# A change to a kernel

A Trainium2 kernel in Tile. Each change is traced through the code before it is run; then its result is given, and at the end why.

## The inputs

From the reference program:

~~~python
kernel_name = 'mk_conv_preact_d4_conv_nhwc96_26d54a'
~~~

The reference program's inputs, by name, type and shape:

~~~text
x: float32 [8, 48, 48, 96]
L0_conv_in_proj_w: float32 [384, 96]
L0_conv_conv_w: float32 [192, 1, 3, 3]
L0_conv_conv_b: float32 [192]
L0_conv_x_proj_weight: float32 [4, 38, 192]
L0_conv_dt_projs_weight: float32 [4, 192, 6]
L0_conv_dt_projs_bias: float32 [4, 192]
L0_conv_A_logs: float32 [768, 16]
L0_conv_Ds: float32 [768]
L0_conv_out_norm_w: float32 [192]
L0_conv_out_norm_b: float32 [192]
L0_conv_out_proj_w: float32 [96, 192]
L1_conv_in_proj_w: float32 [384, 96]
L1_conv_conv_w: float32 [192, 1, 3, 3]
L1_conv_conv_b: float32 [192]
L1_conv_x_proj_w: float32 [4, 48, 192]
L1_conv_dt_proj_w: float32 [4, 192, 16]
L1_conv_dt_proj_b: float32 [4, 192]
L1_conv_A_logs: float32 [768, 16]
L1_conv_Ds: float32 [768]
L1_conv_ln_gamma: float32 [192]
L1_conv_ln_beta: float32 [192]
L1_conv_out_proj_w: float32 [96, 192]
L2_conv_in_proj_w: float32 [384, 96]
L2_conv_conv_w: float32 [192, 1, 3, 3]
L2_conv_conv_b: float32 [192]
L2_conv_x_proj_w: float32 [4, 38, 192]
L2_conv_dt_proj_w: float32 [4, 192, 6]
L2_conv_dt_proj_b: float32 [4, 192]
L2_conv_A_logs: float32 [768, 16]
L2_conv_Ds: float32 [768]
L2_conv_out_norm_g: float32 [192]
L2_conv_out_norm_b: float32 [192]
L2_conv_out_proj_w: float32 [96, 192]
L3_conv_in_proj_w: float32 [96, 384]
L3_conv_conv_w: float32 [192, 1, 3, 3]
L3_conv_conv_b: float32 [192]
L3_conv_x_proj_w: float32 [192, 38]
L3_conv_dt_proj_w: float32 [6, 192]
L3_conv_dt_proj_b: float32 [192]
L3_conv_A_log: float32 [192, 16]
L3_conv_D_skip: float32 [192]
L3_conv_out_proj_w: float32 [192, 96]
L3_conv_ln_g: float32 [192]
L3_conv_ln_b: float32 [192]
~~~

## The kernel

This version passes the check below. Parts that the changes do not touch are left out, as marked.

~~~python
from contextlib import ExitStack
import concourse.bass as bass
import concourse.tile as tile
from concourse import mybir
from concourse._compat import with_exitstack
F32 = mybir.dt.float32
BF16 = mybir.dt.bfloat16
AF = mybir.ActivationFunctionType
ALU = mybir.AluOpType
ENGINES = (
    mybir.EngineType.PE, mybir.EngineType.DVE, mybir.EngineType.Activation,
    mybir.EngineType.Pool, mybir.EngineType.SP,
)
P = 128
NB, H, W, DM = 8, 48, 48, 96
L = H * W
DIN = 192
NS = 16
NLAYER = 4
NPAIR = NB // 2
RANKS = (6, 16, 6, 6)
GROUP = 3
GN_EPS = 1e-5
LN_EPS = 1e-5
DECAY_EPS = 1e-12
LOG_ZERO = -104.0
EDGE = 4 * W
QUAD = 4
PAIRED = NS // 2
ROWS = 10
CHUNKS = [(r * W, min(ROWS, H - r) * W) for r in range(0, H, ROWS)]
NCH = len(CHUNKS)
BANK = 512
SCAN = 16 * W
SCANS = [(s, min(SCAN, L - s)) for s in range(0, L, SCAN)]
EROWS = 3
ECHUNKS = [(r * W, min(EROWS, H - r) * W) for r in range(0, H, EROWS)]
C_CONVW, C_CONVB, C_DTB, C_ALOG, C_D, C_G, C_B = 0, 9, 10, 14, 78, 82, 83
NPAR = 84
def nx(rank):
    return 2 * rank + 4 * NS
def weight_columns(rank):
    o, at = {}, 0
    for name, n in (
        ("inw", 2 * DIN),
        ("xp", 2 * 2 * nx(rank)),
        ("dtw", 4 * DIN),
        ("outw", 2 * DM),
        ("par", 2 * NPAR),
    ):
        o[name] = (at, at + n)
        at += n
    return o, at
@with_exitstack
def ss2d_layers_kernel(ctx: ExitStack, tc: tile.TileContext, x_in, consts, weights, out):
    nc = tc.nc
    cpool = ctx.enter_context(tc.tile_pool(name="const", bufs=1))
    wpool = ctx.enter_context(tc.tile_pool(name="w", bufs=2))
    dpool = ctx.enter_context(tc.tile_pool(name="diag", bufs=1))
    upool = ctx.enter_context(tc.tile_pool(name="u", bufs=4))
    ddpool = ctx.enter_context(tc.tile_pool(name="dd", bufs=2))
    ypool = ctx.enter_context(tc.tile_pool(name="y", bufs=1))
    rpool = ctx.enter_context(tc.tile_pool(name="brow", bufs=2))
    cbpool = ctx.enter_context(tc.tile_pool(name="cb", bufs=9))
    bbpool = ctx.enter_context(tc.tile_pool(name="bb", bufs=3))
    apool = ctx.enter_context(tc.tile_pool(name="da", bufs=4))
    capool = ctx.enter_context(tc.tile_pool(name="carry", bufs=2))
    gnpool = ctx.enter_context(tc.tile_pool(name="gn", bufs=3))
    tmp = ctx.enter_context(tc.tile_pool(name="tmp", bufs=3))
    sm1 = ctx.enter_context(tc.tile_pool(name="sm1", bufs=1))
    sm2 = ctx.enter_context(tc.tile_pool(name="sm2", bufs=2))
    dram = ctx.enter_context(tc.tile_pool(name="dram", bufs=2, space=bass.MemoryType.DRAM))
    pacc = ctx.enter_context(tc.tile_pool(name="pacc", bufs=1, space=bass.MemoryType.PSUM))
    pb = ctx.enter_context(tc.tile_pool(name="pb", bufs=2, space=bass.MemoryType.PSUM))
    psum = ctx.enter_context(tc.tile_pool(name="psum", bufs=2, space=bass.MemoryType.PSUM))
    nc.scalar.preload_act_table_set("natural_log_exp_and_others")
    cst = cpool.tile([P, 2 * P + DM], F32, name="cst")
    nc.sync.dma_start(cst, consts)
    ident = cst[:, 0:P]
    mean_w = cst[:, P : 2 * P]
    group_w = cst[0:DM, 2 * P : 2 * P + DM]
    ones = cpool.tile([P, 1], F32, name="ones")
    nc.gpsimd.memset(ones, 1.0)
    minus = cpool.tile([P, 1], F32, name="minus")
    nc.gpsimd.memset(minus, -1.0)
    ln_eps = cpool.tile([P, 1], F32, name="ln_eps")
    nc.gpsimd.memset(ln_eps, LN_EPS)
    gn_eps = cpool.tile([P, 1], F32, name="gn_eps")
    nc.gpsimd.memset(gn_eps, GN_EPS)
    faded = cpool.tile([P, NPAIR * 12], F32, name="faded")
    decay_eps = cpool.tile([P, 1], F32, name="decay_eps")
    nc.gpsimd.memset(decay_eps, DECAY_EPS)
    PARTS = 3
    NR = PARTS * NS
    pick = cpool.tile([2 * NR, 2, NS], BF16, name="pick")
    sel = cpool.tile([P, 2, NS], F32, name="sel")
# ... lines 97 to 105 left out
    unit = cpool.tile([P, 64], BF16, name="unit")
    nc.gpsimd.memset(unit, 0.0)
    nc.gpsimd.memset(unit[0:1], 1.0)
    unit_row = cpool.tile([P, 1], BF16, name="unit_row")
    nc.gpsimd.memset(unit_row, 1.0)
    twin = cpool.tile([P, 64], F32, name="twin")
    nc.vector.tensor_add(twin, ident[:, 0:64], ident[:, 64:P])
    mine = cpool.tile([P, 2], F32, name="mine")
# ... lines 114 to 116 left out
    off = cpool.tile([P, P], F32, name="off")
    nc.scalar.activation(off, mean_w, AF.Copy, scale=-1.0)
    off_2 = cpool.tile([P, 2, P], F32, name="off_2")
    off_22 = cpool.tile([P, P], F32, name="off_22")
# ... lines 121 to 123 left out
    centre = cpool.tile([P, P], F32, name="centre")
    nc.vector.tensor_add(centre, ident, off)
    centre_22 = cpool.tile([P, P], F32, name="centre_22")
    nc.vector.tensor_add(centre_22, ident, off_22)
    nc.scalar.activation(less, ident, AF.Copy, scale=-1.0)
    minus_group = cpool.tile([DM, DM], F32, name="minus_group")
    nc.scalar.activation(minus_group, group_w, AF.Copy, scale=-1.0)
    class Layer:
        def __init__(self, l):
            self.l = l
            self.rank = r = RANKS[l]
            self.nx = nx(r)
            cols, n = weight_columns(r)
            wt = wpool.tile([P, n], F32, name=f"w_{l}", tag="w")
            nc.sync.dma_start(wt, weights[l])
            part = {k: wt[:, a:b] for k, (a, b) in cols.items()}
            self.inw = part["inw"][0:DM]
            self.xp = part["xp"].rearrange("p (t f m) -> p t f m", t=2, f=2)
            self.dtw = part["dtw"].rearrange("p (k d) -> p k d", k=4)
            self.outw = part["outw"].rearrange("p (t c) -> p t c", t=2)
            self.par = part["par"].rearrange("p (t c) -> p t c", t=2)
            self.diag = None
        def derive(self):
            l = self.l
            self.outw_2 = wpool.tile([P, 2, DM], F32, name=f"outw2_{l}", tag="outw2")
# ... lines 149 to 153 left out
            self.a = wpool.tile([P, 2, 4 * NS], F32, name=f"a_{l}", tag="a")
# ... lines 155 to 157 left out
            self.a2 = wpool.tile([P, 2, 2, 4, PAIRED], F32, name=f"a2_{l}", tag="a2")
            a = self.a.rearrange("p t (k n) -> p t k n", n=NS)
            for g in range(2):
                for h in range(2):
                    for t in range(2):
                        nc.sync.dma_start(
                            self.a2[64 * h : 64 * h + 64, t, g],
                            a[64 * g : 64 * g + 64, t, :, PAIRED * h : PAIRED * h + PAIRED],
                        )
            yield
            self.amax = wpool.tile([P, 2, 4], F32, name=f"amax_{l}", tag="amax")
# ... lines 169 to 172 left out
            self.dsum = wpool.tile([P, 2], F32, name=f"dsum_{l}", tag="dsum")
# ... lines 174 to 177 left out
            self.skip = wpool.tile([P, 2, P], F32, name=f"skip_{l}", tag="skip")
# ... lines 179 to 182 left out
            self.diag = dpool.tile([P, 2, 9, P], F32, name=f"diag_{self.l}", tag="diag")
# ... lines 184 to 191 left out
        def column(self, t, c):
            return self.par[:, int(t == 2), c : c + 1]
# ... lines 194 to 196 left out
    def x_store(l, p):
        if (l, p) not in xs:
            xs[l, p] = dram.tile([2, DM, L], F32, name=f"xs_{l}_{p}", tag=f"xs{p}")
        return xs[l, p]
    def silu(o, i, **kw):
        with tc.issue_after(nc.scalar.activation(o, i, AF.Silu, **kw).ins):
            nc.scalar.preload_act_table_set("natural_log_exp_and_others")
    def bank():
        return psum.tile([P, BANK], F32, name="ps", tag="ps")
    def ends(z):
        return z.rearrange("... (a m) -> ... a m", m=EDGE)[..., 0 : L // EDGE : L // EDGE - 1, :]
    place = {"tiles": 3}
    GATED, READY = "gated", "ready"
    def prologue(l, p, short=False, first=False):
        ly = layers[l]
        gn = gnpool.tile([DM, 2, 2], F32, name=f"gn_{l}_{p}", tag="gn")
        xd = dram.tile([2, 2, ly.nx, L], F32, name=f"xd_{l}_{p}", tag=f"xd{ly.rank}")
        xb = dram.tile([2, 2, PARTS, 2, NS, L], BF16, name=f"xb_{l}_{p}", tag="xb")
        u = [None, None, None]
        state[l, p] = {"gn": gn, "xd": xd, "xb": xb, "u": u}
        src = x_store(l, p)
        def padded(name):
            pad = tmp.tile([P, H + 2, W + 2], F32, name=name, tag="tmp")
            nc.gpsimd.memset(pad[:, 0 : H + 2 : H + 1, :], 0.0)
            nc.gpsimd.memset(pad[:, 1 : H + 1, 0 : W + 2 : W + 1], 0.0)
            return pad
        def convolve(pad, t):
            while place["tiles"] < t and not first:
                yield GATED
            u[t] = upool.tile([P, L], F32, name=f"u_{l}_{p}_{t}", tag="u")
            for c0, m in CHUNKS:
                r0, nr = c0 // W, m // W
                ps = bank()
# ... lines 230 to 250 left out
        for b in range(2):
            x = tmp.tile([DM, L], F32, name=f"x_{l}_{p}_{b}", tag="tmp")
            if l == 0:
                loaded = []
                def load(c0, m):
                    ld = sm2.tile([P, 4, DM], F32, name="ld", tag="ld")
                    nc.sync.dma_start(
                        ld[: m // 4],
                        x_in[2 * p + b, c0 : c0 + m, :].rearrange("(q j) c -> q j c", j=4),
                    )
                    loaded.append(ld)
                load(*CHUNKS[0])
                load(*CHUNKS[1])
                for _ in range(3):
                    yield
                for i, (c0, m) in enumerate(CHUNKS):
                    q, ld = m // 4, loaded[i]
                    ps = bank()
                    for j in range(4):
                        nc.tensor.transpose(
                            ps[0:DM, j * q : (j + 1) * q], ld[:q, j, :], ident[:q, :q]
                        )
                    yield True
                    nc.scalar.copy(
                        x[:, c0 : c0 + m].rearrange("c (q j) -> c j q", j=4),
                        ps[0:DM, :m].rearrange("c (j q) -> c j q", j=4),
                    )
                    if i + 2 < NCH:
                        load(*CHUNKS[i + 2])
                    yield
                nc.sync.dma_start(src[b], x)
            else:
                nc.sync.dma_start(x, src[b])
            for _ in range(4):
                yield
            st = sm1.tile([DM, NCH, 6], F32, name="st", tag="st")
            for i, (c0, m) in enumerate(CHUNKS):
                nc.vector.bn_stats(st[:, i, :], x[:, c0 : c0 + m])
                if i % 2 == 1:
                    yield
            mv = sm1.tile([DM, 2], F32, name="mv", tag="mv")
            nc.vector.bn_aggr(mv, st.rearrange("p a b -> p (a b)"))
            yield
            ps = bank()
            nc.tensor.matmul(ps[0:DM, 0:1], minus_group, mv[:, 0:1], start=True, stop=True)
            yield True
            mg = sm1.tile([DM, 1], F32, name="mg", tag="mg")
            nc.scalar.copy(mg, ps[0:DM, 0:1])
            dv = sm1.tile([DM, 1], F32, name="dv", tag="dv")
            nc.scalar.activation(dv, mv[:, 0:1], AF.Square, bias=mg)
            nc.scalar.activation(dv, dv, AF.Identity, bias=mv[:, 1:2])
            yield
            ps = bank()
            nc.tensor.matmul(ps[0:DM, 0:1], group_w, dv, start=True, stop=True)
            yield True
            scale, shift = gn[:, b, 0:1], gn[:, b, 1:2]
            nc.scalar.activation(scale, ps[0:DM, 0:1], AF.Ln, bias=gn_eps[0:DM])
# ... lines 308 to 312 left out
            q0 = 64 * b
            for c0, m in CHUNKS:
                r0, nr = c0 // W, m // W
                rows = slice(1 + r0, 1 + r0 + nr)
                ps = bank()
                nc.tensor.matmul(
# ... lines 319 to 337 left out
        yield from convolve(pad2, 2)
        def later(i, held, f, *args):
            steps.setdefault(i, []).append((held, f, args))
        def parts_of(o, ph, b, src, dst, rows, m):
            got = {}
            def fetch():
                got["raw"] = raw = sm1.tile([P, L // 4], F32, name="raw", tag="raw")
                for d in range(2):
                    nc.sync.dma_start(raw[rows * d : rows * d + rows, :m], src(d))
            def part_0():
                got["parts"] = parts = sm1.tile([P, PARTS, L // 4], BF16, name="parts", tag="parts")
                nc.scalar.copy(parts[: 2 * rows, 0, :m], got["raw"][: 2 * rows, :m])
            def rest_0():
                raw, at = got["raw"], slice(0, 2 * rows)
                nc.gpsimd.tensor_sub(raw[at, :m], raw[at, :m], got["parts"][at, 0, :m])
            def part_1():
                nc.scalar.copy(got["parts"][: 2 * rows, 1, :m], got["raw"][: 2 * rows, :m])
            def part_2():
                parts, at = got["parts"], slice(0, 2 * rows)
                nc.gpsimd.tensor_sub(parts[at, 2, :m], got["raw"][at, :m], parts[at, 1, :m])
            def store():
                for d in range(2):
                    nc.sync.dma_start(dst(d), got["parts"][rows * d : rows * d + rows, :, :m])
            for i, f in ((0, fetch), (3, part_0), (4, rest_0), (7, part_1), (8, part_2), (11, store)):
                later(o + i, False, f)
        def project(ps, ph, b, half, z, o):
            q = slice(64 * b, 64 * b + 64)
            w = ly.xp[:, 0, ph, :] if half == 0 else ly.xp[q, 1, ph, :]
            z = z(u[b]) if half == 0 else z(u[2])[q]
            nc.tensor.matmul(ps[: ly.nx, o], w, z, start=(half == 0), stop=(half == 1))
        def x_projection(i, ph, b):
            o, got = 15 * i, {}
            def put(ps, c0, m):
                if "xt" not in got:
                    got["xt"] = tmp.tile([ly.nx, L], F32, name=f"xt_{l}_{p}_{ph}_{b}", tag="tmp")
                xt, r0, nr = got["xt"], c0 // W, m // W
                if ph == 0:
                    nc.scalar.copy(xt[:, c0 : c0 + m], ps[: ly.nx, :m])
                else:
                    nc.scalar.copy(
                        xt.rearrange("p (w h) -> p h w", h=H)[:, r0 : r0 + nr, :],
                        ps[: ly.nx, :m].rearrange("p (r w) -> p r w", w=W),
                    )
            def mul(half, c0, m):
                if half == 0:
                    got["ps"] = bank()
                project(got["ps"], ph, b, half, lambda z: z[:, c0 : c0 + m], slice(0, m))
            for j, (c0, m) in enumerate(CHUNKS):
                later(o + 3 * j, True, mul, 0, c0, m)
                later(o + 3 * j + 1, True, mul, 1, c0, m)
                later(o + 3 * j + 2, False, lambda *a: put(got["ps"], *a), c0, m)
            later(o + 15, False, lambda: nc.sync.dma_start(xd[ph, b], got["xt"]))
            row = 2 * ly.rank
            parts_of(
                o + 19, ph, b,
                lambda d: xd[ph, b, row + 2 * NS * d : row + 2 * NS * d + NS, :].rearrange(
                    "n (q m) -> (n q) m", q=4
                ),
                lambda d: xb[ph, b, :, d].rearrange("k n (q m) -> (n q) k m", q=4),
                4 * NS, L // 4,
            )
        def x_projection_of_ends(i, ph, b):
            o, got = 9 * i, {}
            def mul():
                got["ps"] = ps = bank()
                for e in range(2):
                    def end(z):
                        if ph == 0:
                            return z[:, e * (L - EDGE) : e * (L - EDGE) + EDGE]
                        w0 = e * (W - EDGE // H)
                        return z.rearrange("p (h w) -> p w h", w=W)[:, w0 : w0 + EDGE // H, :]
                    for half in range(2):
                        project(ps, ph, b, half, end, slice(e * EDGE, e * EDGE + EDGE))
            def put():
                xt = tmp.tile([ly.nx, 2 * EDGE], F32, name=f"xe_{l}_{p}_{ph}_{b}", tag="tmp")
                nc.scalar.copy(xt, got["ps"][: ly.nx, : 2 * EDGE])
                nc.sync.dma_start(
                    ends(xd[ph, b]), xt.rearrange("n (e m) -> n e m", e=2)
                )
            later(o, True, mul)
            later(o + 1, False, put)
            row = 2 * ly.rank
            def end(d):
                return slice(0, EDGE) if d == 0 else slice(L - EDGE, L)
            parts_of(
                o + 5, ph, b,
                lambda d: xd[ph, b, row + 2 * NS * d : row + 2 * NS * d + NS, end(d)],
                lambda d: xb[ph, b, :, d, :, end(d)].rearrange("k n m -> n k m"),
                NS, EDGE,
            )
        def x_projections(*which):
            for i, (ph, b) in enumerate(which):
                (x_projection_of_ends if short else x_projection)(i, ph, b)
            for i in range(max(steps) + 1):
                held = False
                for holds, f, args in steps.get(i, ()):
                    f(*args)
                    held = held or holds
                yield held
            steps.clear()
# ... lines 438 to 446 left out
    HALF = SCAN // 2
    def load_dt(c):
        r = layers[c.l].rank
        c.dts = sm1.tile([64, SCAN], F32, name="dts", tag="dts")
        for b in c.batches:
            q0 = 32 * b if c.t == 2 else 0
            nc.sync.dma_start(
                c.dts[q0 : q0 + r, : c.m],
                state[c.l, c.p]["xd"][c.ph, b, c.d * r : (c.d + 1) * r, c.c0 : c.c0 + c.m],
            )
    def prepare(c):
        l, p, t, ph, d = c.l, c.p, c.t, c.ph, c.d
        ly, s = layers[l], state[l, p]
        k, r = ph + 2 * d, ly.rank
        dl = ddpool.tile([P, 2, SCAN], F32, name="dl", tag="dl")[:, :, : c.m]
        du = ddpool.tile([P, 2, SCAN], F32, name="du", tag="du")[:, :, : c.m]
# ... lines 463 to 469 left out
        for z in range(0, c.m, HALF):
            m = min(HALF, c.m - z)
            at = slice(z, z + m)
            ps = bank()
            v = ps[:, :m]
            for b in c.batches:
                q0 = 32 * b if t == 2 else 0
                o = ps[64 * b : 64 * b + 64] if t == 2 else ps
                chans = slice(P, DIN) if t == 2 else slice(0, P)
                nc.tensor.matmul(
                    o[:, :m], ly.dtw[q0 : q0 + r, k, chans], dts[q0 : q0 + r, at],
                    start=True, stop=True,
                )
            yield
            e, w1, lg, x = du[:, 0, at], du[:, 1, at], dl[:, 0, at], dl[:, 1, at]
            bias = ly.column(t, C_DTB + k)
            nc.scalar.activation(e, v, AF.Abs, bias=bias)
# ... lines 487 to 493 left out
            for g in range(2):
                nc.tensor.matmul(
                    v[64 * g : 64 * g + 64], unit, unit_row.to_broadcast([P, m]),
                    start=True, stop=False,
                )
            for w, z1 in ((less, w1), (ident, e), (ident, lg), (ident, x)):
                for g in range(2):
                    half = slice(64 * g, 64 * g + 64)
                    nc.tensor.matmul(v[half], w[:, half], z1, start=False, stop=(z1 is x))
                if z1 is e or z1 is x:
                    yield
            def times_u(o):
                if ph == 0:
                    nc.vector.tensor_mul(o, v, u[:, c.c0 + z : c.c0 + z + m])
                    return
                r0 = (c.c0 + z) // H
                nc.vector.tensor_mul(
                    o.rearrange("p (w h) -> p w h", h=H),
                    v.rearrange("p (w h) -> p w h", h=H),
                    u[:, r0 : r0 + m // H, :],
                )
# ... lines 515 to 521 left out
            for g in range(2):
                for h in range(2):
                    nc.scalar.copy(dl[64 * h : 64 * h + 64, g, at], v[64 * g : 64 * g + 64])
            if z + m == c.m:
                if l == NLAYER - 1:
                    c.sum_up()
                c.ready = True
            yield
            times_u(du[:, 0, at])
            yield
            for h in (1, 0):
                nc.scalar.copy(du[64 * h : 64 * h + 64, 1, at], du[64:P, 0, at])
            nc.scalar.copy(du[64:P, 0, at], du[0:64, 0, at])
            if z + m < c.m:
                yield
    def pieces(m):
        return [(z, min(BANK, m - z)) for z in range(0, m, BANK)]
    def spread_rows(o, rows, batches, states):
        for h, (b, n) in enumerate(zip(batches, states)):
            nc.tensor.matmul(
                o[64 * h : 64 * h + 64], pick[:, b, n : n + 1].to_broadcast([2 * NR, 64]), rows,
                start=True, stop=True,
            )
    late_act, late_sums = [], []
    def collected():
        some = bool(late_sums)
        while late_sums:
            late_sums.pop(0)()
        return some
    def catch_up():
        while late_act:
            nc.scalar.copy(*late_act.pop(0))
    class Chunk:
        def __init__(self, l, p, t, ph, d, i, group, turned):
            self.l, self.p, self.t, self.ph, self.d, self.group = l, p, t, ph, d, group
            self.c0, self.m = SCANS[i if d == 0 else len(SCANS) - 1 - i]
            self.first, self.last = i == 0, i == len(SCANS) - 1
            self.turned, self.turns = turned, self.last and d == 0
            self.batches = range(2) if t == 2 else (t,)
            self.brow = self.acc = self.dts = None
            self.ready = False
            self.cb, self.da, self.rq, self.b = {}, {}, {}, {}
        def sum_up(self):
            for g, f in enumerate(self.dl):
                f = f if self.d == 0 else f[:, ::-1]
                nc.vector.tensor_tensor_scan(
                    f, ones.to_broadcast([P, self.m]), f,
                    0.0 if self.first else self.group["sum", g], ALU.mult, ALU.add,
                )
                self.group["sum", g] = z = capool.tile([P, 1], F32, name="sum", tag=f"sum{g}")
                nc.scalar.copy(z, f[:, self.m - 1 : self.m])
        def pooled(self, n):
            return n in (2, 4, 7, 9, 12, 15) and self.l < NLAYER - 1
        def states(self, n):
            return n // 2, n // 2 + PAIRED
        def fetch(self, o, first, n):
            xd = state[self.l, self.p]["xd"]
            b = n % 2 if self.t == 2 else self.t
            for h, i in enumerate(self.states(n)):
                row = 2 * layers[self.l].rank + 2 * NS * self.d + first + i
                nc.sync.dma_start(
                    o[64 * h : 64 * h + 64, : self.m],
                    xd[self.ph, b, row : row + 1, self.c0 : self.c0 + self.m].to_broadcast(
                        [64, self.m]
                    ),
                )
        def load_b(self, n):
            if not self.pooled(n):
                return
            self.b[n] = b = bbpool.tile([P, SCAN], F32, name="bb", tag="bb")
            self.fetch(b, 0, n)
        def weigh(self, n):
            if self.pooled(n):
                b = self.b[n][:, : self.m]
                nc.gpsimd.tensor_mul(b, b, self.du[n % 2])
        def load_rows(self):
            if self.brow is not None:
                return
            self.brow = rpool.tile([2 * NR, SCAN], BF16, name="brow", tag="brow")
            for j, b in enumerate(range(2) if self.t == 2 else (self.t, self.t)):
                nc.sync.dma_start(
                    self.brow[NR * j : NR * j + NR, : self.m],
                    state[self.l, self.p]["xb"][
                        self.ph, b, :, self.d, :, self.c0 : self.c0 + self.m
                    ],
                )
        def load(self, n):
            if n == 0:
                self.load_rows()
            self.cb[n] = cb = cbpool.tile([P, SCAN], F32, name="cb", tag="cb")
            self.fetch(cb, NS, n)
        def decay(self, n):
            if not self.pooled(n):
                self.exp(n, apool.tile([P, SCAN], F32, name="da", tag="da"))
        def exp(self, n, da):
            self.da[n] = da = da[:, : self.m]
            k, i = self.ph + 2 * self.d, n // 2
            nc.scalar.activation(
                da, self.dl[n % 2], AF.Exp,
                scale=layers[self.l].a2[:, int(self.t == 2), n % 2, k, i : i + 1],
            )
        def spread(self, n):
            if self.l == NLAYER - 1:
                self.rq[n] = rq = bbpool.tile([P, SCAN], F32, name="rq", tag="bb")[:, : self.m]
                nc.scalar.activation(rq, self.da[n], AF.Ln, bias=decay_eps)
                nc.scalar.activation(rq, rq, AF.Exp, scale=-1.0)
            if self.pooled(n):
                self.exp(n, pb.tile([P, 2 * BANK], F32, name="b", tag="b"))
                return
            self.b[n] = b = pb.tile([P, 2 * BANK], F32, name="b", tag="b")
# ... lines 632 to 636 left out
        def scan(self, n):
            m = self.m
            way = (lambda z: z) if self.d == 0 else (lambda z: z[:, ::-1])
            carries = self.group["carry"]
            start = 0.0 if self.first else carries[:, n : n + 1]
            da, c = self.da.pop(n), self.cb[n][:, :m]
            b = self.b.pop(n)[:, :m]
            if not self.pooled(n):
                nc.vector.tensor_mul(b, self.du[n % 2], b)
# ... lines 646 to 648 left out
            else:
                h = self.rq.pop(n)
                nc.vector.tensor_mul(b, h, b)
                nc.vector.tensor_tensor_scan(
# ... lines 653 to 656 left out
            if not self.last:
                end = m - 1 if self.d == 0 else 0
                late_act.append((carries[:, n : n + 1], h[:, end : end + 1]))
        def halves(self, z):
            return z.rearrange("p (a m) -> p a m", a=2)
        def y_part(self, y):
            if self.ph == 0:
                return self.halves(y[:, self.c0 : self.c0 + self.m])
            w0, nw = self.c0 // H, self.m // H
            return y.rearrange("p (h w) -> p w h", w=W)[:, w0 : w0 + nw, :].rearrange(
                "p (a w) h -> p a w h", a=2
            )
        def begin_sum(self):
# ... lines 670 to 673 left out
            self.acc = pacc.tile([P, 2, BANK], F32, name="acc", tag="acc")
# ... lines 675 to 678 left out
            for a in range(2):
                for g in range(2):
                    at = slice(64 * g, 64 * g + 64)
                    nc.tensor.matmul(
                        self.acc[at, a, : self.m // 2], w[:, at], self.y_part(z)[:, a],
                        start=True, stop=False,
                    )
        def add_up(self, n):
# ... lines 687 to 690 left out
            pair = n - 1 - (n - 1) % 2
            a = n - 1 - pair
            for g in range(2):
                c = self.halves(self.cb[pair + g][:, : self.m])
                nc.tensor.matmul(
                    self.acc[64 * g : 64 * g + 64, a, : self.m // 2], twin, c[:, a, :],
                    start=False, stop=(pair + 2 == NS and not self.turns),
                )
                if a == 1:
                    del self.cb[pair + g]
            if n == NS and not self.turns:
                late_sums.append(self.collect)
        def collect(self):
            l, p, t, s = self.l, self.p, self.t, state[self.l, self.p]
            if self.ph == self.d == 0 and self.first:
                s["y", t] = ypool.tile([P, L], F32, name=f"y_{l}_{p}_{t}", tag="y")
            acc = self.acc[:, :, : self.m // 2]
            if self.ph == 1:
                acc = acc.rearrange("p a (w h) -> p a w h", h=H)
            nc.scalar.copy(self.y_part(s["y", t]), acc)
            if self.ph == self.d == 1 and self.last:
                if t == 0:
                    s["yd"] = dram.tile([3, P, L], F32, name=f"yd_{l}_{p}", tag="yd")
                nc.sync.dma_start(s["yd"][t], s["y", t])
    class Edge:
        def __init__(self, l, p, t, ph, d):
            self.l, self.p, self.t, self.ph, self.d = l, p, t, ph, d
            self.c0, self.m = 0 if d == 0 else L - EDGE, EDGE
            self.at = slice(self.c0, self.c0 + EDGE)
            self.first, self.last = ph == d == 0, ph == d == 1
            self.batches = range(2) if t == 2 else (t,)
            self.brow = self.acc = self.dts = None
            self.ready = False
            self.cb, self.da, self.rq, self.b = {}, {}, {}, {}
        def sum_up(self):
            f = self.dl[0] if self.d == 0 else self.dl[0][:, ::-1]
            nc.vector.tensor_tensor_scan(
                f, ones.to_broadcast([P, EDGE]), f, 0.0, ALU.mult, ALU.add
            )
            i, k = 12 * self.p + groups.index((self.t, self.ph, self.d)), self.ph + 2 * self.d
            nc.vector.tensor_scalar(
                faded[:, i : i + 1], f[:, EDGE - 1 : EDGE],
                layers[self.l].amax[:, int(self.t == 2), k : k + 1],
                LOG_ZERO, ALU.mult, ALU.is_le,
            )
        @staticmethod
        def quad(z, pitch=EDGE):
            return z[:, : QUAD * pitch].rearrange("p (n m) -> p n m", n=QUAD)[:, :, :EDGE]
        def load_b(self, i):
            pass
        weigh = load_b
        def load(self, i):
            s = state[self.l, self.p]
            if i == 0:
                self.brow = rpool.tile([2 * NR, SCAN], BF16, name="brow", tag="brow")
                for j, b in enumerate(range(2) if self.t == 2 else (self.t, self.t)):
                    nc.sync.dma_start(
                        self.brow[NR * j : NR * j + NR, :EDGE],
                        s["xb"][self.ph, b, :, self.d, :, self.at],
                    )
            row = 2 * layers[self.l].rank + 2 * NS * self.d + NS + QUAD * i
            cb = cbpool.tile([P, SCAN], F32, name="cb", tag="cb")
            self.cb[i] = cb = self.quad(cb)
            for b in self.batches:
                o = cb[64 * b : 64 * b + 64] if self.t == 2 else cb
                rows = s["xd"][self.ph, b, row : row + QUAD, self.at]
                nc.sync.dma_start(
                    o, rows.unsqueeze(0).to_broadcast([64 if self.t == 2 else P, QUAD, EDGE])
                )
        def decay(self, i):
            self.da[i] = da = self.quad(apool.tile([P, SCAN], F32, name="da", tag="da"))
            for j in range(QUAD):
                n = (self.ph + 2 * self.d) * NS + QUAD * i + j
                nc.scalar.activation(
                    da[:, j, :], self.dl[0], AF.Exp,
                    scale=layers[self.l].a[:, int(self.t == 2), n : n + 1],
                )
        def spread(self, i):
            self.rq[i] = rq = self.quad(bbpool.tile([P, SCAN], F32, name="rq", tag="bb"))
            nc.scalar.activation(rq, self.da[i], AF.Ln, bias=decay_eps)
            nc.scalar.activation(rq, rq, AF.Exp, scale=-1.0)
            b = pb.tile([P, 2 * BANK], F32, name="b", tag="b")
            self.b[i] = b = self.quad(b, 2 * BANK // QUAD)
            for j in range(QUAD):
                spread_rows(
                    b[:, j, :], self.brow[:, :EDGE],
                    range(2) if self.t == 2 else (0, 0), [QUAD * i + j] * 2,
                )
        def scan(self, i):
            way = (lambda z: z) if self.d == 0 else (lambda z: z[:, ::-1])
            b, h, c = self.b.pop(i), self.rq.pop(i), self.cb[i]
            nc.vector.tensor_mul(b, self.du[0].unsqueeze(1).to_broadcast([P, QUAD, EDGE]), b)
            nc.vector.tensor_mul(b, h, b)
            for j in range(QUAD):
                nc.vector.tensor_tensor_scan(
                    way(h[:, j, :]), ones.to_broadcast([P, EDGE]), way(b[:, j, :]), 0.0,
                    ALU.mult, ALU.add,
                )
            nc.gpsimd.tensor_mul(c, c, self.da.pop(i))
            nc.gpsimd.tensor_mul(c, c, h)
        def add_up(self, i):
            if i == 0:
                self.acc = pacc.tile([P, 2 * BANK], F32, name="acc", tag="acc")
            c = self.cb.pop(i)
            for j in range(QUAD):
                nc.tensor.matmul(
                    self.acc[:, :EDGE], ident, c[:, j, :],
                    start=(i == j == 0), stop=(QUAD * i + j == NS - 1),
                )
            if QUAD * i + QUAD == NS:
                late_sums.append(self.collect)
        def collect(self):
            l, p, t, s = self.l, self.p, self.t, state[self.l, self.p]
            if self.first:
                s["y", t] = ypool.tile([P, L], F32, name=f"y_{l}_{p}_{t}", tag="y")
# ... lines 806 to 810 left out
            if self.ph == 0:
                v = y[:, self.at]
            else:
                w0 = self.at.start // H
                v = y.rearrange("p (h w) -> p w h", w=W)[:, w0 : w0 + EDGE // H, :]
                acc = acc.rearrange("p (w h) -> p w h", h=H)
            nc.vector.tensor_add(v, v, acc)
            if self.last:
                if t == 0:
                    s["yd"] = dram.tile([3, P, L], F32, name=f"yd_{l}_{p}", tag="yd")
                nc.sync.dma_start(s["yd"][t], y)
    def epilogue(l, p):
        ly, s = layers[l], state[l, p]
        gn, yd, src = s["gn"], s["yd"], x_store(l, p)
        dst = x_store(l + 1, p) if l + 1 < NLAYER else None
        EM = EROWS * W
        def half(b):
            return slice(64 * b, 64 * b + 64)
        def over_channels(ps, z, own, own_2, tiles):
            for t in tiles:
                if t < 2:
                    nc.tensor.matmul(ps[:, t, :], own, z[:, t, :], start=True, stop=False)
                    nc.tensor.matmul(ps[:, t, :], off_2[:, t, :], z[:, 2, :], start=False, stop=True)
                    continue
                for b in range(2):
                    o = ps[half(b), 2, :]
                    nc.tensor.matmul(o, off[:, 0:64], z[:, b, :], start=True, stop=False)
                    nc.tensor.matmul(o, own_2[:, half(b)], z[:, 2, :], start=False, stop=True)
        def three():
            return bank()[:, : 3 * EM].rearrange("p (t m) -> p t m", t=3)
        loaded = {}
        def load(i):
            at = slice(ECHUNKS[i][0], sum(ECHUNKS[i]))
            x = sm2.tile([DM, 2, EM], F32, name="ex", tag="ex")
            nc.sync.dma_start(x, src[:, :, at].rearrange("b c m -> c b m"))
            y = sm2.tile([P, 3, EM], F32, name="ey", tag="ey")
            nc.sync.dma_start(y, yd[:, :, at].rearrange("t p m -> p t m"))
            loaded[i] = x, y
        load(0)
        for _ in range(3):
            yield
        for i, (c0, m) in enumerate(ECHUNKS):
            at = slice(c0, c0 + m)
            x, y = loaded.pop(i)
            ps = three()
            over_channels(ps, y, centre, centre_22, (0, 1))
            yield True
            over_channels(ps, y, centre, centre_22, (2,))
            xn = sm1.tile([DM, 2, EM], F32, name="exn", tag="exn")
# ... lines 860 to 865 left out
            yc = sm1.tile([P, 3, EM], F32, name="eyc", tag="eyc")
# ... lines 867 to 878 left out
            yield
            for t, ts in ((0, slice(0, 2)), (2, slice(2, 3))):
                nc.scalar.activation(
                    yc[:, ts, :], yc[:, ts, :], AF.Identity,
# ... lines 883 to 889 left out
            for b in range(2):
# ... lines 891 to 893 left out
                )
            if i + 1 < len(ECHUNKS):
                load(i + 1)
            yield True
# ... lines 898 to 901 left out
            if dst is not None:
                ps = bank()[0:DM, : 2 * EM].rearrange("p (b m) -> p b m", b=2)
                for b in range(2):
                    nc.tensor.matmul(
                        ps[:, b, :], ident[0:DM, 0:DM], x[:, b, :], start=True, stop=False
                    )
                    nc.tensor.matmul(
                        ps[:, b, :], ly.outw[:, 0, :], yc[:, b, :], start=False, stop=False
                    )
                    nc.tensor.matmul(
                        ps[:, b, :], ly.outw_2[:, b, :], yc[:, 2, :], start=False, stop=True
                    )
                yield True
                nc.scalar.copy(x, ps)
                yield
                nc.sync.dma_start(dst[:, :, at].rearrange("b c m -> c b m"), x)
                continue
            q = m // 2
            ps = bank()[:q, : 4 * DM].rearrange("q (h b c) -> q h b c", h=2, b=2)
            for h in range(2):
                z = slice(h * q, h * q + q)
                for b in range(2):
                    o = ps[:, h, b, :]
                    nc.tensor.matmul(o, x[:, b, z], ident[0:DM, 0:DM], start=True, stop=False)
                    nc.tensor.matmul(o, yc[:, b, z], ly.outw[:, 0, :], start=False, stop=False)
                    nc.tensor.matmul(o, yc[:, 2, z], ly.outw_2[:, b, :], start=False, stop=True)
            yield True
            st = sm2.tile([P, 4, DM], F32, name="eo", tag="ld")
            st = st[:q].rearrange("q (h b) c -> q h b c", h=2)
            nc.scalar.copy(st, ps)
            for b in range(2):
                nc.sync.dma_start(
                    out[2 * p + b, at, :].rearrange("(h q) c -> q h c", h=2), st[:, :, b, :]
                )
            yield
        del state[l, p]
    def drain(g):
        for _ in g:
            pass
    def step(g):
        next(g, None)
    class Side:
        def __init__(self, g=(), total=1):
            self.g, self.total, self.made, self.held = iter(g), total, 0, False
    def side_step(*sides):
        for s in sorted(sides, key=lambda s: (not s.held, s.made / s.total)):
            got = next(s.g, s)
            s.held = got is True
            if got is not s and got is not GATED:
                s.made += 1
                return True
        return False
    marks = []
    def mark():
        marks.append(len(tc._region_blocks()[0].instructions))
    def keep_order(a, b):
        last = {}
        info = mybir.DependencyInfo(mybir.DependencyClass.NoSync, mybir.DependencyReason.DATA)
        for i in tc._region_blocks()[0].instructions[a:b]:
            if i.engine in ENGINES:
                if i.engine in last:
                    tc.add_manual_dep(i, last[i.engine], info, reason="order")
                last[i.engine] = i.name
    groups = [(t, ph, d) for t in range(3) for ph in range(2) for d in range(2)]
    LAG = 2
    LOADS, DECAYS = 3, 2
    def run(pairs, short):
        def units():
            for l, p in pairs:
                for gi, (t, ph, d) in enumerate(groups):
                    if l in short:
                        c = Edge(l, p, t, ph, d)
# ... lines 974 to 976 left out
                    group = {}
                    for i in range(len(SCANS)):
                        c = Chunk(l, p, t, ph, d, i, group, c if d == 1 and i == 0 else None)
                        for n in range(NS):
                            yield (l, p, (gi * len(SCANS) + i) * NS + n), c, n
        def begin(l, p, first=False):
            if l not in layers:
                layers[l] = Layer(l)
            return prologue(l, p, l in short, first)
        todo = list(units())
        def rest_of_sum(k):
            before = todo[k - 1][1] if k > 0 else None
            if isinstance(before, Chunk) and (k == len(todo) or todo[k][1] is not before):
                before.add_up(NS)
        def get_ready(k):
            def early(ahead, what):
                for i in range(0 if k == 0 else k + ahead, min(k + ahead + 1, len(todo))):
                    getattr(todo[i][1], what)(todo[i][2])
            early(LOADS + 1, "load_b")
# ... lines 996 to 998 left out
            if k < len(todo):
                (l, p, _), c, n = todo[k]
                if n == 0 and c.first and l not in short:
                    c.group["carry"] = capool.tile([P, NS], F32, name="carry", tag="carry")
                c.spread(n)
            early(DECAYS, "weigh")
            for i in range(k + DECAYS if k else 1, min(k + DECAYS + 1, len(todo))):
                todo[i][1].decay(todo[i][2])
        rest = begin(*pairs[0], first=True)
        while next(rest) is not READY:
            pass
        rest = Side(rest)
        chunks = list(dict.fromkeys(c for _, c, _ in todo))
        drain(prepare(chunks[0]))
        behind = ahead = Side()
        coming = iter(())
        done = None
        mark()
        get_ready(0)
        for k, ((l, p, unit), c, n) in enumerate(todo):
            at = pairs.index((l, p))
            following = pairs[at + 1] if at + 1 < len(pairs) else None
            if l in short and unit == 0:
                mark()
            per = NS // QUAD if l in short else NS
            all_units = len(groups) * (per if l in short else len(SCANS) * per)
            place["tiles"] = 3 * unit // all_units
            if done:
                behind, done = Side(epilogue(*done), 195), None
            if unit == LAG and following:
                ahead = Side(begin(*following), 300)
            if k == 0:
                coming_to = 1
                coming = prepare(chunks[coming_to])
            if n == max(0, per - 1 - DECAYS):
                while coming_to < len(chunks) and not chunks[coming_to].ready:
                    next(coming)
            if n == 6 and coming_to < len(chunks):
                z = chunks[coming_to]
                if (z.l, z.p) == (l, p):
                    z.load_rows()
            if n == 10 and coming_to + 1 < len(chunks):
                z = chunks[coming_to + 1]
                if (z.l, z.p) == (l, p):
                    load_dt(z)
            busy = collected()
            get_ready(k + 1)
            catch_up()
            c.scan(n)
            if n == per - 1:
                drain(coming)
# ... lines 1050 to 1052 left out
                coming_to = chunks.index(c) + 2
                coming = prepare(chunks[coming_to]) if coming_to < len(chunks) else iter(())
            def beside():
                step(coming)
                for _ in range(10 if l in short else 0 if ends else 1):
                    side_step(rest) or side_step(behind, ahead)
            ends = l not in short and k > LAG and todo[k - LAG][2] == 0
            if busy and l not in short:
                beside()
            if k >= LAG:
                (bl, bp, _), b, bn = todo[k - LAG]
                rest_of_sum(k - LAG)
                if bl in short:
                    collected()
                b.add_up(bn)
                if k > LAG and todo[k - LAG - 1][0][:2] != (bl, bp):
                    done = todo[k - LAG - 1][0][:2]
            if not (busy and l not in short):
                beside()
        for i in range(len(todo) - LAG, len(todo)):
            collected()
            rest_of_sum(i)
            todo[i][1].add_up(todo[i][2])
            catch_up()
        collected()
        rest_of_sum(len(todo))
        collected()
        drain(epilogue(*pairs[-1]))
    last = NLAYER - 1
    run([(l, p) for l in range(NLAYER) for p in range(NPAIR)], (last,))
    keep_order(*marks[:2])
    every = sm1.tile([P, 1], F32, name="every", tag="every")
    nc.vector.tensor_reduce(every, faded, mybir.AxisListType.X, ALU.min)
    ps = bank()
    nc.tensor.matmul(ps[0:1, 0:1], every, ones, start=True, stop=True)
    again = sm1.tile([1, 1], mybir.dt.int32, name="again", tag="again")
    nc.vector.tensor_scalar(again, ps[0:1, 0:1], P - 0.5, None, ALU.is_lt)
    with tc.If(nc.values_load(again, min_val=0, max_val=1) > 0):
        run([(last, p) for p in range(NPAIR)], ())
_KEYS = {
    0: ("L0_conv_", "in_proj_w", "conv_w", "conv_b", "x_proj_weight", "dt_projs_weight",
        "dt_projs_bias", "A_logs", "Ds", "out_norm_w", "out_norm_b", "out_proj_w"),
    1: ("L1_conv_", "in_proj_w", "conv_w", "conv_b", "x_proj_w", "dt_proj_w", "dt_proj_b",
        "A_logs", "Ds", "ln_gamma", "ln_beta", "out_proj_w"),
    2: ("L2_conv_", "in_proj_w", "conv_w", "conv_b", "x_proj_w", "dt_proj_w", "dt_proj_b",
        "A_logs", "Ds", "out_norm_g", "out_norm_b", "out_proj_w"),
    3: ("L3_conv_", "in_proj_w", "conv_w", "conv_b", "x_proj_w", "dt_proj_w", "dt_proj_b",
        "A_log", "D_skip", "ln_g", "ln_b", "out_proj_w"),
}
def _pack(l, inputs):
    import numpy as np
# ... lines 1104 to 1115 left out
    def both(a):
        return np.stack([a[:P], np.concatenate([a[P:], a[P:]])], axis=1)
    phases = [
        np.concatenate([xp[ph, :r], xp[ph + 2, :r], xp[ph, r:], xp[ph + 2, r:]]).T
        for ph in range(2)
# ... lines 1121 to 1134 left out
    w = np.zeros((P, n), np.float32)
    w[:DM, slice(*cols["inw"])] = inw.T
    w[:, slice(*cols["xp"])] = both(np.stack(phases, axis=1)).reshape(P, -1)
    flat = dtw.transpose(2, 0, 1).reshape(r, 4 * DIN)
    w[:r, slice(*cols["dtw"])] = flat
    w[32 : 32 + r, slice(*cols["dtw"])] = flat
    w[:, slice(*cols["outw"])] = both(outw.T).reshape(P, -1)
    w[:, slice(*cols["par"])] = both(par).reshape(P, -1)
    return w
def kernel(**inputs):
# ... lines 1145 to 1155 left out
    for l in range(NLAYER):
        arrays[f"w{l}_dram"] = _pack(l, inputs)
    nc = bacc.Bacc("TRN2", target_bir_lowering=False, num_devices=1)
    args = {
        n: nc.dram_tensor(n, a.shape, mybir.dt.from_np(a.dtype), kind="ExternalInput").ap()
        for n, a in arrays.items()
    }
    out = nc.dram_tensor("out_dram", (NB, L, DM), F32, kind="ExternalOutput").ap()
# ... lines 1164 to 1171 left out
~~~

## The check

Each version is built for the chip and then run in the instruction-level simulator with its race detector on. The run must end, and the outputs must be finite and agree with the reference within bounds. A version can fail by a data race, a semaphore race, a deadlock, NaN or inf, wrong values, a read of memory that it has not written, or a refusal by the build. The simulator fills memory that was never written with NaN and refuses most reads of bytes that still belong to an earlier tile. Tile gives a tile its slot at its first write; tiles of one tag take their slots in the order in which the code first writes them, while other ready work may be reordered; a deadlock over slots is found when the kernel is built. The race detector takes semaphore waits and drains, with what follows from them, as order. Queue order serves between TensorE's matmuls and transposes, except in the row-tile case below; on another engine it does not order a compute instruction's write after an earlier compute instruction's read, whatever the distance. It also counts as data races, when nothing orders them, two engines on one PSUM bank and 32-partition quadrant, reads included; two matmuls from different row tiles of one tiling mode into one bank and quadrant; and two Pool instructions in which different Q7 cores both read or both write the same 16 partitions, the cores being counted from each operand's start partition. A wait on an engine's compute instruction covers its earlier compute instructions. Most reads of SBUF or PSUM bytes last written under another tensor's name are refused, padding included.

## Change 1, to the kernel above

~~~diff
--- before.py
+++ after.py
@@ -278,10 +278,14 @@
                     if i + 2 < NCH:
                         load(*CHUNKS[i + 2])
                     yield
-                nc.sync.dma_start(src[b], x)
-            else:
-                nc.sync.dma_start(x, src[b])
-            for _ in range(4):
+            for c0, m in CHUNKS:
+                piece = slice(c0, c0 + m)
+                if l == 0:
+                    nc.sync.dma_start(src[b, :, piece], x[:, piece])
+                else:
+                    nc.sync.dma_start(x[:, piece], src[b, :, piece])
+                yield
+            for _ in range(2):
                 yield
             st = sm1.tile([DM, NCH, 6], F32, name="st", tag="st")
             for i, (c0, m) in enumerate(CHUNKS):
@@ -386,7 +390,10 @@
                 later(o + 3 * j, True, mul, 0, c0, m)
                 later(o + 3 * j + 1, True, mul, 1, c0, m)
                 later(o + 3 * j + 2, False, lambda *a: put(got["ps"], *a), c0, m)
-            later(o + 15, False, lambda: nc.sync.dma_start(xd[ph, b], got["xt"]))
+            def store(c0, m):
+                nc.sync.dma_start(xd[ph, b, :, c0 : c0 + m], got["xt"][:, c0 : c0 + m])
+            for j, (c0, m) in enumerate(CHUNKS):
+                later(o + 3 * j + 3 if ph == 0 else o + 14 + j // 2, False, store, c0, m)
             row = 2 * ly.rank
             parts_of(
                 o + 19, ph, b,
@@ -542,7 +549,11 @@
                 o[64 * h : 64 * h + 64], pick[:, b, n : n + 1].to_broadcast([2 * NR, 64]), rows,
                 start=True, stop=True,
             )
-    late_act, late_sums = [], []
+    late_act, late_sums, late_stores = [], [], []
+    def store_some(n):
+        for _ in range(min(n, len(late_stores))):
+            o, z, at = late_stores.pop(0)
+            nc.sync.dma_start(o[:, at], z[:, at])
     def collected():
         some = bool(late_sums)
         while late_sums:
@@ -711,7 +722,10 @@
             if self.ph == self.d == 1 and self.last:
                 if t == 0:
                     s["yd"] = dram.tile([3, P, L], F32, name=f"yd_{l}_{p}", tag="yd")
-                nc.sync.dma_start(s["yd"][t], s["y", t])
+                for z in range(0, L, SCAN // 2):
+                    late_stores.append((s["yd"][t], s["y", t], slice(z, z + SCAN // 2)))
+                if t == 2:
+                    store_some(NS)
     class Edge:
         def __init__(self, l, p, t, ph, d):
             self.l, self.p, self.t, self.ph, self.d = l, p, t, ph, d
@@ -1023,6 +1037,7 @@
             per = NS // QUAD if l in short else NS
             all_units = len(groups) * (per if l in short else len(SCANS) * per)
             place["tiles"] = 3 * unit // all_units
+            store_some(1)
             if done:
                 behind, done = Side(epilogue(*done), 195), None
             if unit == LAG and following:
~~~

### Trace

1. The diff, hunk by hunk.
 - H1 (`prologue`): the whole-tile DMA between `x` (tag `tmp`) and `src[b]` (tag `xs{p}`) becomes five column pieces with a yield after each, then two yields.
 - H2 (`x_projection`): the single store of `xt` (tag `tmp`) into `xd[ph, b]` becomes five column stores, at steps that depend on `ph`.
 - H3: new list `late_stores` and function `store_some(n)`, which issues SP DMAs.
 - H4 (`Chunk.collect`): the store of `y` (tag `y`, bufs=1) into `yd[t]` is queued in pieces; for `t == 2` it is flushed at once.
 - H5 (`run`): `store_some(1)` once per unit.

2. H1, coverage. `CHUNKS` comes from rows 0, 10, 20, 30, 40, so its pieces are (0,480), (480,480), (960,480), (1440,480), (1920,384), ending at 2304 = L. For l == 0 the `nc.scalar.copy` loop over the same chunks has written all of `x` before the first piece is stored. Each DMA is [96, 480] fp32 on both sides, or [96, 384] for the last, contiguous along the row, on SP. There is no cast, transpose or PSUM.

3. H1, are any bytes of `x` read before they arrive when l > 0? `bn_stats(st[:, i, :], x[:, c0 : c0 + m])` comes after all five loads in program order, and Tile tracks read-after-write on the tile, so each gets its wait. Issue order on SP proves no completion order, since the Trainium skill says two DMAs through one engine are not ordered. Here the dependency runs through Tile's semaphores. The source `xs` of layer l, pair p was written by the epilogue of layer l-1, four pairs back, piece by piece in `ECHUNKS`. Overlapping DRAM regions of the same named tile are tracked too. For l == 0 the epilogue reads `src[:, :, at]` later, and the pieces cover it.

4. H1, yield counts. Before: 4 per batch; now 5 + 2 = 7, so 6 more per prologue. `Side(..., 300)` uses its total only as a ratio in `s.made / s.total`. A full pair has 12 groups × 3 scans × 16 = 576 units; a short pair has 48 units with up to 10 steps each. How the loop finishes a late prologue lies in lines left out (partly lines 1050 to 1052). The printed lines tie no correctness to the exact number. The added yields are plain, so no PSUM `held` mark changes, and the order of first writes in tag `tmp` within the generator is unchanged.

5. H2, ph == 0. `put` for j runs at o+3j+2, `store` at o+3j+3: puts at o+2, o+5, o+8, o+11, o+14 and stores at o+3, o+6, o+9, o+12, o+15. Each store reads `got["xt"][:, c0 : c0 + m]`, the same columns that `put` wrote through `xt[:, c0 : c0 + m]`. `c0, m` go in as arguments, so there is no late binding.

6. H2, ph == 1. Here `put` writes through the rearrangement `"p (w h) -> p h w"`, so one put scatters over all columns, and no column piece is complete until the fifth. Do the stores run early? They sit at o+14 (j = 0, 1), o+15 (j = 2, 3), o+16 (j = 4), while the last put sits at o+14. Within step o+14 the list order is append order: the first loop appended that put, the second loop appended the stores afterwards. So put precedes store in the program, and Tile orders the DMA after the ScalarE writes. This is the tightest spot of the hunk, and the loop order closes it.

7. H2, overlap with the next projection. The next i starts at o+15, with its own `got`; its `xt` is first written at o+17, after the last store at o+16. No old tile is read after its successor's first write here, and `tmp` has three slots. The `fetch` of `parts_of` sits at o+19, after every store of that `xd[ph, b]`; the generator runs past it, since part `store` is at o+30, so no store step is dropped. The inner `store` of `parts_of` is a separate local name.

8. H2, first write of `xd`. Its first write moves from o+15 to o+3 for ph == 0. The readers of the pair two back come earlier in the program; the running pair reads its own `xd` tile.

9. H3/H4, piece sums. SCAN = 768, so pieces are 384 wide: starts 0, 384, 768, 1152, 1536, 1920, the last ending at 2304. Six pieces cover L. `o[:, at]` on `s["yd"][t]` is [128, 384], as is `z[:, at]`; both are fp32.

10. H4, is the single `y` slot overwritten before the queued reads? For t = 0 or 1, suppose the final collect runs in unit k. `store_some(1)` in units k+1 to k+6 issues all six. The next `y` tile is first written by the collect of group (t+1, 0, 0), scan 0. That chunk has 16 units and is not `turns` (it is not last), so its collect comes 16 units after k. Six is less than sixteen: the old tile's final reader is issued ten units before the new tile's first write. Tile then makes that write wait for the DMAs.

11. H4, t == 2. Six entries are appended and `store_some(NS)` issues min(16, 6) = 6 at once. Earlier entries were used up long before, since t = 2 itself spans 12 chunks. Hence nothing remains at a pair's end.

12. Is `yd` complete when the epilogue loads it? At unit k where `k - LAG` opens the next pair, `rest_of_sum` queues the last collect and `done` is set. In unit k+1 `Side(epilogue(*done), 195)` is built, but a generator does not run until stepped. `busy = collected()` runs first and issues the t = 2 stores; `beside()` comes after it. So `s["yd"]` exists and all 18 pieces precede `load(0)`. At the layer 2 to layer 3 change, `if bl in short: collected()` also runs directly after `rest_of_sum`. Edges store `yd` directly and leave the queue empty.

13. End of a run. The tail calls `collected()` after `rest_of_sum(len(todo))`, before `drain(epilogue(*pairs[-1]))`; for Chunks this flushes t = 2. No entry crosses into the `tc.If` body or is lost at its end.

14. `keep_order(*marks[:2])` ties each engine to program order. All the new SP DMAs depend on program-earlier producers only, and steps 7 and 10 show slot releases also earlier, so no wait cycle forms. SBUF space is unchanged: no tile is added.

15. Weighing. The riskiest access is the deferred read of the single-buffered `y`; `store_some(1)` per unit against sixteen units closes it. The ph == 1 column stores close by append order at o+14. No fault was found; the remaining doubt is in the left-out pacing lines. The forecast is a pass.

Verdict before the run: it passes the check (chance of passing: 90 in 100).

### Result

The version passed the check.

## Why change 1 passed

A near version produced NaN or inf:

~~~text
NonfiniteError: yd_0_0_4621 has 18432 nan elements, 33.33333333333333%
~~~

From that version to this one:

~~~diff
--- before.py
+++ after.py
@@ -725,4 +725,6 @@
                 for z in range(0, L, SCAN // 2):
                     late_stores.append((s["yd"][t], s["y", t], slice(z, z + SCAN // 2)))
+                if t == 2:
+                    store_some(NS)
     class Edge:
         def __init__(self, l, p, t, ph, d):
@@ -1036,5 +1038,5 @@
             all_units = len(groups) * (per if l in short else len(SCANS) * per)
             place["tiles"] = 3 * unit // all_units
-            store_some(NS if done else 1)
+            store_some(1)
             if done:
                 behind, done = Side(epilogue(*done), 195), None
@@ -1091,5 +1093,4 @@
         rest_of_sum(len(todo))
         collected()
-        store_some(NS)
         drain(epilogue(*pairs[-1]))
     last = NLAYER - 1
~~~

The easiest place to break is the last third of `yd`. Its pieces are now queued in `late_stores`, while `load(0)` of the epilogue reads all three slabs through `yd[:, :, at]`. Tile orders a read only behind writes already written in the program, so the stores must come first there. In `collect`, `if t == 2: store_some(NS)` ensures it: the collect that queues the six pieces issues them itself.

The near version relied on `store_some(NS if done else 1)`, which runs before `collected()` in the unit. `rest_of_sum` appends the last collect to `late_sums` in the same unit that sets `done`. In the next unit the flush therefore finds no t = 2 pieces; `collected()` queues them afterwards, and `beside()` then steps the epilogue.

The message fits: one `load` covers 3 × 128 × 144 = 55296 elements, and 18432 is 128 × 144, exactly one slab. The message names only `yd_0_0_4621`; that the reader is `load(0)` with slab 2 is likely. The check's NaN fill of unwritten memory turns the early read into NaN.

Slabs 0 and 1 are safe because six pieces, one per unit, are gone before the next `y` tile's first write, 16 units after the collect.

On a chip. No chip run of this version is shown, and a pass in the simulator leaves that open.

The trace in hindsight. The forecast was right. Step 12 decided it: `collected()` issues the t = 2 stores before `beside()` can step the epilogue, all 18 pieces ahead of `load(0)`. Steps 10 and 11 close the single `y` slot, with recounts of 6 pieces, 16 units and 12 chunks correct.

Step 14's "ties each engine to program order" is too wide: `keep_order(*marks[:2])` covers the instructions between the first two marks, up to the first short unit. The new DMAs written after the second mark, those of the `tc.If` body among them, have no such tie; for them the absence of a wait cycle rests on the build that passed.

Step 4 left the pacing after six extra yields open because lines of `run` are left out; the pass settles it for this build only. The trace's "riskiest access", the deferred read of `y`, is a real risk, but the near version broke at the one step 12 covers.

To carry over. When a DMA store is moved into a queue that is drained later, find the first reader of its destination and check that the drain runs after the last append and before that reader is written in the program, not merely in the same unit.
